# A change to a kernel

A Trainium2 kernel in raw Bass. Each change is traced through the code before it is run; then its result is given, and at the end why.

## The inputs

From the reference program:

~~~python
kernel_name = 'mk_xattn_ffn_d1_seqx_r8_200a4c'
~~~

The reference program's inputs, by name, type and shape:

~~~text
x: float32 [4, 256, 128]
ctx_1024: float32 [4, 256, 128]
L0_ffn_gate_w: float32 [128, 8]
L0_ffn_gate_b: float32 [8]
L0_ffn_w1: float32 [8, 128, 512]
L0_ffn_w3: float32 [8, 128, 512]
L0_ffn_w2: float32 [8, 512, 128]
~~~

## The kernel

This version passes the check below. Parts that the changes do not touch are left out, as marked.

~~~python
from contextlib import ExitStack
import numpy as np
import concourse.bass as bass
from concourse import mybir
P = 128
BATCH, SEQ, D = 4, 256, 128
HEADS, HEAD_DIM = 16, 8
EXPERTS, FFN, TOP_K = 8, 512, 2
EPS = 1e-5
TILES = BATCH * SEQ // P
TPB = SEQ // P
GROUPS = HEADS // 4
ROWS = 32
QK_COLS = 3 * HEAD_DIM
MAX_COL = QK_COLS + 4
VCOLS = HEAD_DIM + 1
VHIGH = 4 * VCOLS
VROWS = 2 * VHIGH
HALF = HEADS // 2
SCORE_COLS = SEQ + P
FT = FFN // P
TOKENS = BATCH * SEQ
CHUNK = 512
CHUNKS = TOKENS // CHUNK
UNITS = 2 * CHUNKS * FT
LAG = 3
def constants():
    def high(a):
        bits = np.ascontiguousarray(a, np.float32).view(np.uint32).astype(np.uint64)
        return ((bits + 0x800) & 0xFFFFF000).astype(np.uint32).view(np.float32)
# ... lines 31 to 44 left out
def build(nc, x, ctx_in, gate_w, gate_b, w1, w3, w2, consts, out, c_dram):
    F32, F32R, BF16 = mybir.dt.float32, mybir.dt.float32r, mybir.dt.bfloat16
    ALU, ACT, AX = mybir.AluOpType, mybir.ActivationFunctionType, mybir.AxisListType
    ds = bass.ds
    with ExitStack() as stack:
        def sb(name, shape, dt=F32):
            return stack.enter_context(nc.sbuf_tensor(name, shape, dt))
        def sem(name):
            return stack.enter_context(nc.semaphore(name))
# ... lines 54 to 65 left out
        w1_sb = sb("w1_sb", [P, EXPERTS * FFN])
        w3_sb = sb("w3_sb", [P, EXPERTS * FFN])
        w2_sb = sb("w2_sb", [P, EXPERTS * FFN])
# ... lines 69 to 90 left out
        x_mid = sb("x_mid", [P, TILES, D])
# ... lines 92 to 103 left out
        wh = [[sb(f"wh{m}_{i}", [P, FFN], F32R) for m in range(3)] for i in range(2)]
        wl = [[sb(f"wl{m}_{i}", [P, FFN], F32R) for m in range(3)] for i in range(2)]
# ... lines 106 to 112 left out
        banks = stack.enter_context(nc.psum_tensor("banks", [P, 8, 512], F32))
        s1 = banks[:, 0:2]
        s2 = [banks[:, 2:4], banks[:, 4:6]]
        pv = banks[:, 6]
        misc = banks[:, 7]
# ... lines 118 to 121 left out
        w_sb = (w1_sb, w3_sb, w2_sb)
        first_s1 = ((s1, banks[:, 5:7]), (banks[:, 2:4], s1), (banks[:, 5:7], s1))
        by_scores = s1[:, :, SCORE_COLS:SCORE_COLS + VROWS]
        in_misc = misc[:, 0:TPB * VROWS].rearrange("p (t c) -> p t c", t=TPB)
        def diagonal(bank):
            return bank.rearrange("p (a b) -> p a b", b=SEQ)[:, :, 0:P]
        const_in = sem("const_in")
        first_in = sem("first_in")
        k_loaded = sem("k_loaded")
        v_loaded = sem("v_loaded")
        rest_in = sem("rest_in")
        gate_in = sem("gate_in")
        w_in = sem("w_in")
        comb_out = sem("comb_out")
        comb_in = [sem(f"comb_in{i}") for i in range(2)]
        out_sem = sem("out_sem")
        dve_chain = sem("dve_chain")
        pool_chain = sem("pool_chain")
        masks_ready = sem("masks_ready")
# ... lines 141 to 152 left out
        q_max_ready = sem("q_max_ready")
        s2_done = [sem(f"s2_done{i}") for i in range(2)]
        exp_done = [sem(f"exp_done{i}") for i in range(2)]
        low_done = [sem(f"low_done{i}") for i in range(2)]
        pv_done = [sem(f"pv_done{i}") for i in range(2)]
        pv_kept = sem("pv_kept")
        pv_turned = [sem(f"pv_turned{i}") for i in range(2)]
        attn_done = [sem(f"attn_done{i}") for i in range(2)]
        x_norm_ready = sem("x_norm_ready")
        x_turned = sem("x_turned")
        xh_ready = sem("xh_ready")
        xl_ready = sem("xl_ready")
        gate_ready = sem("gate_ready")
        logits_done = sem("logits_done")
# ... lines 167 to 171 left out
        w_first_high = sem("w_first_high")
        w_first = sem("w_first")
        w_high = sem("w_high")
# ... lines 175 to 182 left out
        summed = [sem(f"summed{i}") for i in range(2)]
        y_turned = sem("y_turned")
        y_ready = sem("y_ready")
        def after(n):
            return n + 1
        block = stack.enter_context(nc.Block())
        X_PIECES = ((0, 4), (4, 6), (6, 8))
        LAST = BATCH - 1
        PAIRS = EXPERTS // 2
        @block.sync
        def _(sp):
            tiled = lambda a: a.rearrange("(n p) d -> p n d", p=P)
            sp.dma_start(x_in[:, 0:TPB], tiled(x)[:, 0:TPB]).then_inc(first_in, 16)
            sp.dma_start(k_in[:], tiled(ctx_in)[:, 0:TPB]).then_inc(k_loaded, 16)
            sp.dma_start(v_in[:], tiled(ctx_in)[:, 0:TPB]).then_inc(v_loaded, 16)
            sp.dma_start(x_in[:, TPB:], tiled(x)[:, TPB:]).then_inc(rest_in, 16)
            sp.dma_start(gate_sb[:], gate_w).then_inc(gate_in, 16)
            sp.dma_start(bias_sb[:], gate_b.partition_broadcast(P)).then_inc(gate_in, 16)
            for w_sb_, w in ((w1_sb, w1), (w3_sb, w3)):
                sp.dma_start(w_sb_[:].rearrange("p (e f) -> p e f", e=EXPERTS),
                             w.rearrange("e d f -> d e f")).then_inc(w_in, 16)
            sp.dma_start(w2_sb[:].rearrange("p (n d) -> p n d", d=D),
                         w2.rearrange("(n p) d -> p n d", p=P)).then_inc(w_in, 16)
            with sp.Fori(1, BATCH) as b:
                sp.wait_ge(k_nat_ready, b)
                sp.dma_start(k_in[:], tiled(ctx_in)[:, ds(TPB * b, TPB)]).then_inc(k_loaded, 16)
                sp.wait_ge(v_ready[0], b)
                sp.wait_ge(v_ready[1], b)
                sp.dma_start(v_in[:], tiled(ctx_in)[:, ds(TPB * b, TPB)]).then_inc(v_loaded, 16)
            sp.wait_ge(comb_turned, 1)
            for q in range(P // 32):
                sp.dma_start(c_dram[:, 32 * q:32 * q + 32].rearrange("(c i) j -> i c j", i=32),
                             comb_t[32 * q:32 * q + 32, :].rearrange("i (c j) -> i c j", j=32))\
                    .then_inc(comb_out, 16)
            sp.wait_ge(comb_out, 16 * (P // 32))
            rows = c_dram.rearrange("(e n) t -> e (n t)", e=EXPERTS)
            def load_comb(i, e):
                sp.dma_start(comb_all[i][:], rows[ds(e, 1), :].rearrange("a t -> (a t)")
                             .partition_broadcast(P)).then_inc(comb_in[i], 16)
# ... lines 222 to 236 left out
        def _(pe):
            for s in (*pv_done, *pv_turned, up_done, *down_done):
                pe.sem_inc(s, 1)
            def stack_group(g, bank):
                for nat, at in ((q_nat, 0), (k_nat, SEQ)):
                    for t in range(TPB):
                        src = nat[:, t * HEADS + 4 * g:t * HEADS + 4 * g + 4, :]
                        last = nc.tensor.transpose(bank[:, at + t * P:at + (t + 1) * P],
                                                   src.rearrange("p h r -> p (h r)"), ident)
                last.then_inc(stacked, 1)
            def masked(banks_, mask):
                for j in range(2):
                    nc.tensor.matmul(diagonal(banks_[:, j]), cb[:, 0, :],
                                     mask.unsqueeze(1).broadcast_to([P, 2, P]),
                                     start=True, stop=False, skip_group_check=True)
            def rows_of(half, j):
                return slice(ROWS * (2 * half + j), ROWS * (2 * half + j + 1))
            def scores_for_maxima(g, half, s1=s1):
                masked(s1, cb[:, 1, :])
                for j in range(2):
                    q, k = qk_t[rows_of(half, j), g, 0, :], qk_t[rows_of(half, j), g, 1, :]
                    nc.tensor.matmul(s1[:, j, P:P + SEQ], q[:, P:SEQ], k[:, 0:SEQ],
                                     start=False, stop=False, skip_group_check=True)
                for j in range(2):
                    q, k = qk_t[rows_of(half, j), g, 0, :], qk_t[rows_of(half, j), g, 1, :]
                    last = nc.tensor.matmul(s1[:, j, 0:P], q[:, 0:P], k[:, 0:P],
                                            start=False, stop=True, skip_group_check=True)
                last.then_inc(s1_done[half], 1)
            def scores_for_exp(g, half):
                masked(s2[half], cb[:, 2, :])
                for j in range(2):
                    q, k = q_max_t[rows_of(half, j), g, :], qk_t[rows_of(half, j), g, 1, :]
                    nc.tensor.matmul(s2[half][:, j, 0:SEQ], k[:, 0:P], q[:, 0:SEQ],
                                     start=False, stop=False, skip_group_check=True)
                for j in range(2):
                    q, k = q_max_t[rows_of(half, j), g, :], qk_t[rows_of(half, j), g, 1, :]
                    last = nc.tensor.matmul(s2[half][:, j, SEQ:SEQ + P], k[:, P:SEQ], q[:, P:SEQ],
                                            start=False, stop=True, skip_group_check=True)
                last.then_inc(s2_done[half], 1)
# ... lines 276 to 290 left out
            def turn_max():
                for t in range(TPB):
                    last = nc.tensor.transpose(misc[:, t * P:(t + 1) * P],
                                               max_nat[:, t].rearrange("p h r -> p (h r)"), ident)
                last.then_inc(max_turned, 1)
            def turn_values(grp, to):
                for t in range(TPB):
                    for i in range(2):
                        last = nc.tensor.matmul(to[:, t, i * VHIGH:(i + 1) * VHIGH],
                                                o_t[:, 2 * grp + i, t * P:(t + 1) * P], fold,
                                                start=True, stop=True)
                last.then_inc(pv_turned[grp], 1)
            def turn_x(tiles):
                for i, t in enumerate(tiles):
                    last = nc.tensor.transpose(misc[:, i * P:(i + 1) * P], x_norm[:, t, :], ident)
                last.then_inc(x_turned, 1)
# ... lines 307 to 332 left out
            pe.wait_ge(max_done[0], 3)
            pe.wait_ge(stack_kept, GROUPS)
            scores_for_exp(0, 1)
            def sequence(b, last_one):
                for g in range(GROUPS):
                    n = 4 * b + g
                    more = [not last_one or g + ahead < GROUPS for ahead in range(4)]
                    if more[1]:
                        pe.wait_ge(q_max_ready, n + 2)
                        pe.wait_ge(exp_done[0], after(n + 1))
                        scores_for_exp((g + 1) % GROUPS, 0)
                    if more[3]:
                        pe.wait_ge(max_done[1], n + 3)
                        if g == 0:
                            pe.wait_ge(attn_done[1], after(b))
                        pe.wait_ge(stack_kept, n + 4)
                        scores_for_maxima((g + 3) % GROUPS, 0)
                    pe.wait_ge(pv_kept, after(n))
                    if not last_one and g == 2:
                        turn_values(0, by_scores)
                    if last_one and g == 2:
                        pe.wait_ge(xl_ready, 1)
                        turn_values(0, in_misc)
                    if last_one and g == 3:
                        pe.wait_ge(exp_done[0], after(n + 1))
                        pe.wait_ge(w_first, 2)
                        up(0, 0, 0)
                    if g % 2 == 0:
                        pe.wait_ge(v_ready[g // 2], b + 1)
                    pe.wait_ge(low_done[0], n + 1)
                    values(g, 0)
                    if more[2]:
                        pe.wait_ge(max_split, n + 3)
                        pe.wait_ge(stack_kept, GROUPS * BATCH if last_one else n + 4)
                        turn_max()
                    if more[1]:
                        pe.wait_ge(exp_done[1], after(n + 1))
                        scores_for_exp((g + 1) % GROUPS, 1)
                    pe.wait_ge(low_done[1], n + 1)
                    values(g, 1)
                    if more[3]:
                        pe.wait_ge(max_done[0], n + 4)
                        if g == 2:
                            pe.wait_ge(attn_done[0], after(b + 1))
                        scores_for_maxima((g + 3) % GROUPS, 1)
                        if g == GROUPS - 1:
                            pe.wait_ge(pv_kept, after(n + 1))
                            turn_values(1, by_scores)
                    if not last_one:
                        if g == 0:
                            pe.wait_ge(q_nat_ready, b + 2)
                            pe.wait_ge(k_nat_ready, b + 2)
                        pe.wait_ge(q_max_ready, n + 3)
                        stack_group(g, misc)
                    if last_one and g == 1:
                        pe.wait_ge(q_max_ready, n + 3)
                        pe.wait_ge(x_norm_ready, 1)
                        turn_x(range(4))
                    if last_one and g == 2:
                        pe.wait_ge(attn_done[0], after(b + 1))
                        pe.wait_ge(x_norm_ready, 2)
                        turn_x(range(4, 6))
                    if last_one and g == 3:
                        up(1, 0, 0)
                        pe.wait_ge(xl_ready, 2)
                        pe.wait_ge(pv_kept, after(n + 1))
                        turn_values(1, in_misc)
            def gate(tiles):
                for t in tiles:
                    o = misc[:, SEQ + t * EXPERTS:SEQ + (t + 1) * EXPERTS]
                    at = slice(t * P, (t + 1) * P)
                    nc.tensor.matmul(o, xh[:, at], gate_hl[:, 0, :], start=True, stop=False)
                    nc.tensor.matmul(o, xh[:, at], gate_hl[:, 1, :], start=False, stop=False)
                    last = nc.tensor.matmul(o, xl[:, at], gate_hl[:, 0, :], start=False, stop=True)
                return last
            def up(k, base, pair):
                i, c, j = k // (CHUNKS * FT) % 2, k // FT % CHUNKS, k % FT
                n = k % UNITS
                turn = base + k // 2
                if c == 0 and j == 0 and k:
                    pe.wait_ge(w_split[i], after(3 * (pair + k // UNITS - 1 + i) + 1))
                xs = slice(c * CHUNK, (c + 1) * CHUNK)
                js = slice(j * P, (j + 1) * P)
                for m, ps in ((0, g_ps[n % 2]), (1, u_ps[n % 2])):
                    if m == 0:
                        pe.wait_ge(silu_done[n % 2], after(turn))
                    else:
                        if c == 0 and j == 0 and k:
                            pe.wait_ge(w_split[i], after(3 * (pair + k // UNITS - 1 + i) + 2))
                        pe.wait_ge(mul_done[n % 2], after(turn))
                    nc.tensor.matmul(ps, wh[i][m][:, js], xh[:, xs], start=True, stop=False)
                    nc.tensor.matmul(ps, wh[i][m][:, js], xl[:, xs], start=False, stop=False)
                    last = nc.tensor.matmul(ps, wl[i][m][:, js], xh[:, xs], start=False, stop=True)
                last.then_inc(up_done, 1)
            def down(k, pair):
# ... lines 428 to 436 left out
                nc.tensor.matmul(d_ps[c], wh[i][2][:, js], l, start=False, stop=False)
                nc.tensor.matmul(d_ps[c], wl[i][2][:, js], h, start=False,
                                 stop=j == FT - 1).then_inc(down_done[k % 4], 1)
            with pe.Fori(0, LAST) as b:
                sequence(b, False)
            sequence(LAST, True)
            up(2, 0, 0)
            pe.wait_ge(attn_done[1], after(BATCH))
            pe.wait_ge(gate_ready, 1)
            gate(range(6))
            pe.wait_ge(x_norm_ready, 3)
            turn_x(range(6, 8))
            pe.wait_ge(xl_ready, 3)
            gate(range(6, 8)).then_inc(logits_done, 1)
            pe.wait_ge(w_first, 3)
            with pe.Fori(0, PAIRS - 1) as pair:
                for k in range(UNITS):
                    up(k + LAG, UNITS // 2 * pair, pair)
                    down(k, pair)
            pair = PAIRS - 1
# ... lines 457 to 460 left out
            for c in range(CHUNKS):
                pe.wait_ge(summed[c], after(EXPERTS))
                for t in range(CHUNK // P):
                    last = nc.tensor.transpose(banks[:, 6 + c, t * P:(t + 1) * P],
# ... lines 465 to 467 left out
        def _(act):
            for s in (*exp_done, pv_kept, *silu_done):
                act.sem_inc(s, 1)
            act.dma_start(cf[:], consts).then_inc(const_in, 16)
            act.wait_ge(k_loaded, 16)
            k_src = k_in[:].rearrange("p n (h c) -> p (n h) c", c=HEAD_DIM)
            nc.scalar.activation(k_rows[:, :, 2, :].bitcast(F32R), k_src, ACT.Copy)
            nc.scalar.activation(k_rows[:, :, 0, :].bitcast(F32R), k_src, ACT.Copy)
            act.wait_ge(const_in, 16)
            nc.scalar.activation(k_nat[:, :, QK_COLS:ROWS], k_const, ACT.Copy)\
                .then_inc(k_high, 1)
            def keep_stack(g, bank, count):
                act.wait_ge(stacked, count)
                nc.scalar.activation(qk_t[:, g].rearrange("p a t -> p (a t)"), bank,
                                     ACT.Copy).then_inc(stack_kept, 1)
            def exponentials(g, half, n):
                act.wait_ge(s2_done[half], n + 1)
                if not (isinstance(n, int) and n == 0):
                    act.wait_ge(low_done[half], n)
                    act.wait_ge(pv_done[half], after(n - 1))
                src = s2[half][:, :, 0:SCORE_COLS]
                nc.scalar.activation(probs[half][:], src, ACT.Exp)
                nc.scalar.activation(p_high[g % 2][half][:], src, ACT.Exp)\
                    .then_inc(exp_done[half], 1)
            for g, bank in enumerate((misc, banks[:, 2], banks[:, 3], banks[:, 4])):
                keep_stack(g, bank, g + 1)
            for half in range(2):
                exponentials(0, half, 0)
            def keep_sums(g, b, n):
                act.wait_ge(pv_done[1], after(n + 1))
                act.wait_ge(pv_turned[g // 2], after(b))
                nc.scalar.activation(o_t[:, g, :], pv[0:VROWS, 0:SEQ], ACT.Copy)\
                    .then_inc(pv_kept, 1)
            def sequence(b, last_one):
                for g in range(GROUPS):
                    n = 4 * b + g
                    if last_one and g == GROUPS - 1:
                        silu_unit(0, 0)
                        keep_sums(g, b, n)
                        silu_unit(1, 0)
                    elif g == GROUPS - 1:
                        exponentials(g + 1, 0, n + 1)
                        keep_sums(g, b, n)
                        exponentials(g + 1, 1, n + 1)
                    else:
                        exponentials(g + 1, 0, n + 1)
                        exponentials(g + 1, 1, n + 1)
                        keep_sums(g, b, n)
                    if last_one and g < 3:
                        act.wait_ge(w_in, 48)
                        nc.scalar.activation(wh[0][g][:], w_sb[g][:, 0:FFN], ACT.Copy)\
                            .then_inc(w_first_high, 1)
                    if not last_one:
                        keep_stack(g, misc, n + GROUPS + 1)
                    if last_one and g in (1, 2):
                        keep_x(g - 1)
            def keep_x(piece):
                act.wait_ge(x_turned, piece + 1)
                lo, hi = X_PIECES[piece]
                nc.scalar.activation(xh[:, lo * P:hi * P], misc[:, 0:(hi - lo) * P],
                                     ACT.Copy).then_inc(xh_ready, 1)
            def silu_unit(k, pair):
                act.wait_ge(up_done, after(UNITS * pair + k + 1))
                act.wait_ge(mul_done[k % 2], after(UNITS // 2 * pair + k // 2))
                nc.scalar.activation(silu[k % 2][:], g_ps[k % 2], ACT.Silu)\
                    .then_inc(silu_done[k % 2], 1)
            def high_unit(k, pair):
                act.wait_ge(mul_done[k % 2], after(UNITS // 2 * pair + k // 2 + 1))
                act.wait_ge(down_done[k % 4], after(UNITS // 4 * pair + k // 4))
                nc.scalar.activation(hh[k % 4][:], hid[k % 2][:], ACT.Copy)\
                    .then_inc(hh_done[k % 4], 1)
            with act.Fori(0, LAST) as b:
                sequence(b, False)
            sequence(LAST, True)
            high_unit(0, 0)
            keep_x(2)
            act.wait_ge(shifted, 1)
            nc.scalar.activation(prob[:], logits[:], ACT.Exp).then_inc(gate_exp, 1)
            with act.Fori(0, PAIRS - 1) as pair:
                for k in range(UNITS):
                    silu_unit(k + 2, pair)
                    high_unit(k + 1, pair)
# ... lines 550 to 556 left out
        def _(pool):
# ... lines 558 to 560 left out
            def link(ins, base=0):
                pool_steps[0] += 1
                ins.then_inc(pool_chain, 1)
                pool.wait_ge(pool_chain, base + pool_steps[0])
            def none(n):
                return zeros[:, 0:n * HEAD_DIM].rearrange("p (n c) -> p n c", c=HEAD_DIM)
            k_src = k_in[:].rearrange("p n (h c) -> p (n h) c", c=HEAD_DIM)
            def low_keys():
                nc.gpsimd.tensor_tensor(k_rows[:, :, 1, :].bitcast(F32R), k_src,
                                        k_rows[:, :, 0, :], ALU.subtract).then_inc(k_nat_ready, 1)
            def keys(b, base):
                pool.wait_ge(k_loaded, 16 * b + 16)
                nc.gpsimd.tensor_tensor(k_rows[:, :, 2, :].bitcast(F32R), k_src,
                                        none(TPB * HEADS), ALU.add)
                link(nc.gpsimd.tensor_tensor(k_rows[:, :, 0, :].bitcast(F32R), k_src,
                                             none(TPB * HEADS), ALU.add), base)
                low_keys()
            def parts(t, grp, low):
                first = (t * HEADS + grp * HALF) * VROWS + (VHIGH if low else 0)
                flat = v_pad[:, first:first + 4 * (VROWS + VCOLS)]\
                    .rearrange("p (h c) -> p h c", c=VROWS + VCOLS)[:, :, 0:VCOLS]
                flat2 = v_pad[:, first + 4 * VROWS:first + 4 * VROWS + 4 * (VROWS + VCOLS)]\
                    .rearrange("p (h c) -> p h c", c=VROWS + VCOLS)[:, :, 0:VCOLS]
                return flat, flat2
            def value_columns(b, grp, base):
                pool.wait_ge(v_loaded, 16 * b + 16)
                for low in (False, True):
                    for t in range(TPB):
                        for i, dst in enumerate(parts(t, grp, low)):
                            at = (2 * grp + i) * 4 * HEAD_DIM
                            src = v_in[:, t, at:at + 4 * HEAD_DIM]\
                                .rearrange("p (h c) -> p h c", c=HEAD_DIM)
                            if low:
                                last = nc.gpsimd.tensor_tensor(
                                    dst[:, :, 0:HEAD_DIM], src,
                                    parts(t, grp, False)[i][:, :, 0:HEAD_DIM].bitcast(F32),
                                    ALU.subtract)
                            else:
                                last = nc.gpsimd.tensor_tensor(dst[:, :, 0:HEAD_DIM], src,
                                                               none(4), ALU.add)
                    if not low:
                        link(last, base)
                last.then_inc(v_ready[grp], 1)
            def low_probs(g, n):
                pool.wait_ge(exp_done[0], after(n + 1))
                nc.gpsimd.tensor_tensor(p_low[g % 2][0][:], probs[0][:],
                                        p_high[g % 2][0][:].bitcast(F32), ALU.subtract)\
                    .then_inc(low_done[0], 1)
            def inverse_root(tiles, count):
                pool.wait_ge(var_ready, count)
                nc.gpsimd.tensor_tensor(rstd[:, tiles], veps[:, tiles], power[:, tiles], ALU.pow)\
                    .then_inc(rstd_ready, 1)
            nc.gpsimd.memset(power[:], -0.5)
            link(nc.gpsimd.memset(zeros[:], 0.0))
            nc.gpsimd.memset(v_pad[:].bitcast(F32), 0.0).then_inc(pool_chain, 1)
            pool_steps[0] += 1
            inverse_root(slice(0, TPB), 1)
            pool.wait_ge(k_high, 1)
            low_keys()
            pool.wait_ge(pool_chain, 2)
            for t in range(TPB):
                for grp in range(2):
                    for dst in parts(t, grp, False):
                        nc.gpsimd.memset(dst[:, :, HEAD_DIM:VCOLS].bitcast(F32), 1.0)
            value_columns(0, 0, 0)
            low_probs(0, 0)
            value_columns(0, 1, 0)
            inverse_root(slice(TPB, TILES), 2)
            nc.gpsimd.memset(acc[:], 0.0)
            def sequence(b, last_one, base):
                for g in range(GROUPS):
                    n = 4 * b + g
                    if not last_one and g == 0:
                        pool.wait_ge(stacked, n + GROUPS)
                        keys(b + 1, base)
                    if not (last_one and g == GROUPS - 1):
                        low_probs(g + 1, n + 1)
                    if not last_one and g % 2:
                        pool.wait_ge(pv_done[1], after(n + 1))
                        value_columns(b + 1, g // 2, base)
                    if last_one and g == 0:
                        inverse_root(slice(0, TPB * LAST), 3)
                    if last_one and g < 3:
                        pool.wait_ge(w_first_high, g + 1)
                        nc.gpsimd.tensor_tensor(wl[0][g][:], w_sb[g][:, 0:FFN],
                                                wh[0][g][:].bitcast(F32), ALU.subtract)\
                            .then_inc(w_first, 1)
            before = pool_steps[0]
            with pool.Fori(0, LAST) as b:
                pool_steps[0] = before
                sequence(b, False, 3 * b)
            assert pool_steps[0] == before + 3
            sequence(LAST, True, 0)
            inverse_root(slice(TPB * LAST, TILES), 4)
            def low_unit(k, pair):
                pool.wait_ge(hh_done[k % 4], UNITS // 4 * pair + k // 4 + 1)
                pool.wait_ge(down_done[k % 4], after(UNITS // 4 * pair + k // 4))
                nc.gpsimd.tensor_tensor(hl[k % 4][:], hid[k % 2][:], hh[k % 4][:].bitcast(F32),
                                        ALU.subtract).then_inc(hl_done[k % 4], 1)
            def add_chunk(c, count):
                pool.wait_ge(scaled[c], after(count))
                pool.wait_ge(summed[c], after(count - 1))
                nc.gpsimd.tensor_tensor(acc[:, c, :], acc[:, c, :], part[c][:], ALU.add)\
                    .then_inc(summed[c], 1)
            def experts(pair, last_one):
                for k in range(UNITS):
                    if not (last_one and k + LAG + 2 >= UNITS):
                        low_unit(k + LAG + 2, pair)
                    if k % FT == FT - 1:
                        add_chunk(k // FT % CHUNKS, 2 * pair + k // (FT * CHUNKS) + 1)
# ... lines 671 to 676 left out
        def _(dve):
# ... lines 678 to 680 left out
            def link(ins, base=0):
                steps[0] += 1
                ins.then_inc(dve_chain, 1)
                dve.wait_ge(dve_chain, base + steps[0])
# ... lines 685 to 687 left out
            def moments(src, tiles, scale, base):
                for t in tiles:
                    last = nc.vector.bn_stats(bn[:, t, :], src[:, t, :])
                link(last, base)
                for t in tiles:
                    last = nc.vector.bn_aggr(stats[:, 2 * t:2 * t + 2], bn[:, t, :])
                link(last, base)
                at = slice(tiles[0], tiles[-1] + 1)
                nc.vector.tensor_scalar(veps[:, at], var[:, at], EPS, scale, ALU.add, ALU.mult)\
                    .then_inc(var_ready, 1)
# ... lines 698 to 705 left out
            def queries(b_next, base):
                for t in range(TPB):
                    at = TPB * b_next + t
                    last = nc.vector.tensor_scalar(
                        q_norm[:, t, :], x_in[:, ds(at, 1), :].rearrange("p a d -> p (a d)"),
                        stats[:, ds(2 * at, 1)], rstd[:, ds(at, 1)],
                        ALU.subtract, ALU.mult)
                link(last, base)
                src = q_norm[:].rearrange("p n (h c) -> p (n h) c", c=HEAD_DIM)
                rows = q_nat[:, :, 0:QK_COLS].rearrange("p n (r c) -> p n r c", c=HEAD_DIM)
                link(nc.vector.tensor_copy(
                    rows[:, :, 0:2, :].bitcast(F32R),
                    src.unsqueeze(2).broadcast_to([P, TPB * HEADS, 2, HEAD_DIM])), base)
                nc.vector.tensor_tensor(rows[:, :, 2, :].bitcast(F32R), src, rows[:, :, 0, :],
                                        ALU.subtract).then_inc(q_nat_ready, 1)
            def maxima(half, count, s1=s1):
                if half == 0 and not (isinstance(count, int) and count == 1):
                    dve.wait_ge(max_split, count - 1)
                dve.wait_ge(s1_done[half], count)
                hs = slice(2 * half, 2 * half + 2)
                nc.vector.tensor_reduce(neg_max[:, 0, hs], s1[:, :, 0:P], AX.X, ALU.max,
                                        negate=True)
                return nc.vector.tensor_reduce(neg_max[:, 1, hs], s1[:, :, P:P + SEQ], AX.X,
                                               ALU.max, negate=True).then_inc(max_done[half], 1)
            def split_maxima(base, count):
                if not (isinstance(count, int) and count == 1):
                    dve.wait_ge(max_turned, count - 1)
                dve.wait_ge(max_done[0], count)
                dve.wait_ge(max_done[1], count)
                link(nc.vector.tensor_copy(max_nat[:, :, :, MAX_COL].bitcast(F32R), neg_max[:]),
                     base)
                nc.vector.tensor_tensor(max_nat[:, :, :, MAX_COL + 1].bitcast(F32R), neg_max[:],
                                        max_nat[:, :, :, MAX_COL], ALU.subtract)\
                    .then_inc(max_split, 1)
            def place_maxima(g, count):
                dve.wait_ge(max_turned, count)
                dve.wait_ge(stack_kept, count)
                nc.vector.tensor_tensor(q_max_t[:, g, :], misc[:, 0:SEQ],
                                        qk_t[:, g, 0, :].bitcast(F32), ALU.add)\
                    .then_inc(q_max_ready, 1)
            def finish_heads(b, grp, base, turned):
                dve.wait_ge(pv_turned[grp], after(b + 1))
                o = turned.rearrange("p t (h c) -> p t h c", c=VCOLS)
                link(nc.vector.reciprocal(r_den[:], o[:, :, :, HEAD_DIM]), base)
                nc.vector.tensor_tensor(
                    attn[:], o[:, :, :, 0:HEAD_DIM],
                    r_den[:].unsqueeze(3).broadcast_to([P, TPB, HALF, HEAD_DIM]), ALU.mult)\
                    .then_inc(attn_done[grp], 1)
            def add_residual(b, grp):
                dve.wait_ge(attn_done[grp], after(b + 1))
                cols = slice(grp * HALF * HEAD_DIM, (grp + 1) * HALF * HEAD_DIM)
                return nc.vector.tensor_tensor(
                    x_mid[:, ds(TPB * b, TPB), cols], attn[:].rearrange("p t h c -> p t (h c)"),
                    x_in[:, ds(TPB * b, TPB), cols], ALU.add)
            def low_probs(g, n):
                dve.wait_ge(exp_done[1], after(n + 1))
                nc.vector.tensor_tensor(p_low[g % 2][1][:], probs[1][:],
                                        p_high[g % 2][1][:].bitcast(F32), ALU.subtract)\
                    .then_inc(low_done[1], 1)
# ... lines 765 to 774 left out
            def x_mid_normalised(tiles, count):
                dve.wait_ge(rstd_ready, count)
                for t in tiles:
                    last = nc.vector.tensor_scalar(x_norm[:, t, :], x_mid[:, t, :],
                                                   stats[:, 2 * t:2 * t + 1], rstd[:, t:t + 1],
                                                   ALU.subtract, ALU.mult)
                    if t in (3, 5, 7):
                        last.then_inc(x_norm_ready, 1)
            def low_x(piece):
                dve.wait_ge(xh_ready, piece + 1)
                lo, hi = X_PIECES[piece]
                nc.vector.tensor_tensor(xl[:, lo * P:hi * P], misc[:, 0:(hi - lo) * P],
                                        xh[:, lo * P:hi * P].bitcast(F32),
                                        ALU.subtract).then_inc(xl_ready, 1)
            def keep_logits():
                dve.wait_ge(logits_done, 1)
                nc.vector.tensor_tensor(
                    logits[:],
                    misc[:, SEQ:SEQ + TILES * EXPERTS].rearrange("p (t e) -> p t e", e=EXPERTS),
                    bias_sb[:].unsqueeze(1).broadcast_to([P, TILES, EXPERTS]), ALU.add)\
                    .then_inc(logits_kept, 1)
            def sequence(b, last_one, per):
                base = per * b
                for g in range(GROUPS):
                    n = 4 * b + g
                    more = [not last_one or g + ahead < GROUPS for ahead in range(4)]
                    low_probs(g, n)
                    if last_one and g == 2:
                        low_x(0)
                    if last_one and g == 3:
                        low_x(1)
                        multiply(0, 0)
                    if more[3]:
                        if not last_one and g == 2:
                            dve.wait_ge(pv_turned[0], after(b + 1))
                        maxima(0, n + 4)
                    if more[2]:
                        place_maxima((g + 2) % GROUPS, n + 3)
                    if not last_one and g == 0:
                        dve.wait_ge(stacked, 4 * b + GROUPS)
                        queries(b + 1, base)
                    if g >= 2:
                        finish_heads(b, g - 2, base, in_misc if last_one else by_scores)
                    if more[3]:
                        maxima(1, n + 4)
                        split_maxima(base, n + 4)
                    if g >= 2:
                        last = add_residual(b, g - 2)
                    if last_one and g == 0:
                        moments(x_mid, range(TPB * LAST), 1.0, base)
                    if last_one and g == 1:
                        x_mid_normalised(range(TPB * LAST), 3)
                        dve.wait_ge(gate_in, 32)
                        link(nc.vector.tensor_copy(gate_hl[:, 0, :], gate_sb[:]), base)
                        nc.vector.tensor_tensor(gate_hl[:, 1, :], gate_sb[:],
                                                gate_hl[:, 0, :].bitcast(F32),
                                                ALU.subtract).then_inc(gate_ready, 1)
                return last
            def multiply(k, pair):
                dve.wait_ge(silu_done[k % 2], after(UNITS // 2 * pair + k // 2 + 1))
                dve.wait_ge(hl_done[(k - 2) % 4],
                            after(UNITS // 4 * pair + (k - 2) // 4 + 1))
                nc.vector.tensor_tensor(hid[k % 2][:], silu[k % 2][:], u_ps[k % 2], ALU.mult)\
                    .then_inc(mul_done[k % 2], 1)
            before = steps[0]
            PER = 8
            with dve.Fori(0, LAST) as b:
                steps[0] = before
                sequence(b, False, PER)
            assert steps[0] - before == PER, steps[0] - before
            steps[0] = before
            base = PER * LAST
            link(sequence(LAST, True, PER), base)
            moments(x_mid, range(TPB * LAST, TILES), 1.0, base)
            multiply(1, 0)
            x_mid_normalised(range(TPB * LAST, TILES), 4)
            low_x(2)
            keep_logits()
            dve.wait_ge(logits_kept, 1)
            def split_weights(i, m, e, count):
                src = w_sb[m][:, ds(e * FFN, FFN)]
                ins = nc.vector.tensor_copy(wh[i][m][:], src)
                ins.then_inc(w_high, 1)
                dve.wait_ge(w_high, count)
                nc.vector.tensor_tensor(wl[i][m][:], src, wh[i][m][:].bitcast(F32),
                                        ALU.subtract).then_inc(w_split[i], 1)
            link(nc.vector.tensor_reduce(row[:], logits[:], AX.X, ALU.max), base)
            nc.vector.tensor_tensor(logits[:], logits[:],
                                    row[:].unsqueeze(2).broadcast_to([P, TILES, EXPERTS]),
                                    ALU.subtract).then_inc(shifted, 1)
            multiply(2, 0)
            dve.wait_ge(gate_exp, 1)
# ... lines 867 to 885 left out
            def scale(k, pair):
                i, c = k // (CHUNKS * FT), k // FT % CHUNKS
                dve.wait_ge(down_done[k % 4], after(UNITS // 4 * pair + k // 4 + 1))
                dve.wait_ge(comb_in[i], 16 * (pair + 1))
                dve.wait_ge(summed[c], after(2 * pair + i))
                nc.vector.tensor_tensor(part[c][:], d_ps[c],
                                        comb_all[i][:, c * CHUNK:(c + 1) * CHUNK], ALU.mult)\
                    .then_inc(scaled[c], 1)
            def experts(pair, last_one):
                count = 6 * pair
                for k in range(UNITS):
                    if k < 2:
                        dve.wait_ge(up_done, after(UNITS * pair))
                        split_weights(1, k, 2 * pair + 1, count + k + 1)
                    if k == 2:
                        dve.wait_ge(down_done[3], after(UNITS // 4 * pair))
                        split_weights(1, k, 2 * pair + 1, count + k + 1)
                    if not last_one and k in (6, 7):
                        dve.wait_ge(up_done, after(UNITS * pair + UNITS // 2))
                        split_weights(0, k - 6, 2 * pair + 2, count + k - 6 + 4)
                    if not last_one and k == 8:
                        dve.wait_ge(down_done[3], after(UNITS // 4 * pair + UNITS // 8))
                        split_weights(0, k - 6, 2 * pair + 2, count + k - 6 + 4)
                    if not (last_one and k + LAG + 1 >= UNITS):
                        multiply(k + LAG + 1, pair)
                    if k % FT == FT - 1:
                        scale(k, pair)
            for k in range(3, LAG + 1):
                multiply(k, 0)
            with dve.Fori(0, PAIRS - 1) as pair:
                experts(pair, False)
            experts(PAIRS - 1, True)
            half = TILES // 2
            for c in range(CHUNKS):
                dve.wait_ge(y_turned, c + 1)
                nc.vector.tensor_tensor(
# ... lines 922 to 925 left out
_INS = ["x", "ctx_1024", "L0_ffn_gate_w", "L0_ffn_gate_b", "L0_ffn_w1", "L0_ffn_w3", "L0_ffn_w2"]
def kernel(**inputs):
# ... lines 928 to 935 left out
    args = [nc.dram_tensor(name, a.shape, mybir.dt.from_np(a.dtype), kind="ExternalInput").ap()
            for name, a in arrays.items()]
    out = nc.dram_tensor("out", (TOKENS, D), mybir.dt.float32, kind="ExternalOutput").ap()
    c_dram = nc.dram_tensor("c_dram", (EXPERTS * TILES, P), mybir.dt.float32, kind="Internal").ap()
# ... lines 940 to 943 left out
~~~

## The check

Each version is built for the chip and then run in the instruction-level simulator with its race detector on. The run must end, and the outputs must be finite and agree with the reference within bounds. A version can fail by a data race, a semaphore race, a deadlock, NaN or inf, wrong values, a read of memory that it has not written, or a refusal by the build. The simulator fills memory that was never written with NaN and refuses most reads of bytes that still belong to an earlier tile.

## Change 1, to the kernel above

~~~diff
--- before.py
+++ after.py
@@ -131,6 +131,7 @@
         v_loaded = sem("v_loaded")
         rest_in = sem("rest_in")
         gate_in = sem("gate_in")
+        w_first_in = sem("w_first_in")
         w_in = sem("w_in")
         comb_out = sem("comb_out")
         comb_in = [sem(f"comb_in{i}") for i in range(2)]
@@ -186,7 +187,7 @@
         def after(n):
             return n + 1
         block = stack.enter_context(nc.Block())
-        X_PIECES = ((0, 4), (4, 6), (6, 8))
+        X_PIECES = ((0, 4), (4, 8))
         LAST = BATCH - 1
         PAIRS = EXPERTS // 2
         @block.sync
@@ -198,11 +199,13 @@
             sp.dma_start(x_in[:, TPB:], tiled(x)[:, TPB:]).then_inc(rest_in, 16)
             sp.dma_start(gate_sb[:], gate_w).then_inc(gate_in, 16)
             sp.dma_start(bias_sb[:], gate_b.partition_broadcast(P)).then_inc(gate_in, 16)
-            for w_sb_, w in ((w1_sb, w1), (w3_sb, w3)):
-                sp.dma_start(w_sb_[:].rearrange("p (e f) -> p e f", e=EXPERTS),
-                             w.rearrange("e d f -> d e f")).then_inc(w_in, 16)
-            sp.dma_start(w2_sb[:].rearrange("p (n d) -> p n d", d=D),
-                         w2.rearrange("(n p) d -> p n d", p=P)).then_inc(w_in, 16)
+            for experts, signal in ((slice(0, 1), w_first_in), (slice(1, EXPERTS), w_in)):
+                for w_sb_, w in ((w1_sb, w1), (w3_sb, w3)):
+                    sp.dma_start(w_sb_[:].rearrange("p (e f) -> p e f", e=EXPERTS)[:, experts],
+                                 w.rearrange("e d f -> d e f")[:, experts]).then_inc(signal, 16)
+                tiles = slice(experts.start * FT, experts.stop * FT)
+                sp.dma_start(w2_sb[:].rearrange("p (n d) -> p n d", d=D)[:, tiles],
+                             w2.rearrange("(n p) d -> p n d", p=P)[:, tiles]).then_inc(signal, 16)
             with sp.Fori(1, BATCH) as b:
                 sp.wait_ge(k_nat_ready, b)
                 sp.dma_start(k_in[:], tiled(ctx_in)[:, ds(TPB * b, TPB)]).then_inc(k_loaded, 16)
@@ -351,12 +354,8 @@
                     if not last_one and g == 2:
                         turn_values(0, by_scores)
                     if last_one and g == 2:
-                        pe.wait_ge(xl_ready, 1)
+                        pe.wait_ge(q_max_ready, GROUPS * BATCH)
                         turn_values(0, in_misc)
-                    if last_one and g == 3:
-                        pe.wait_ge(exp_done[0], after(n + 1))
-                        pe.wait_ge(w_first, 2)
-                        up(0, 0, 0)
                     if g % 2 == 0:
                         pe.wait_ge(v_ready[g // 2], b + 1)
                     pe.wait_ge(low_done[0], n + 1)
@@ -384,22 +383,13 @@
                             pe.wait_ge(k_nat_ready, b + 2)
                         pe.wait_ge(q_max_ready, n + 3)
                         stack_group(g, misc)
-                    if last_one and g == 1:
-                        pe.wait_ge(q_max_ready, n + 3)
+                    if last_one and g == 2:
+                        pe.wait_ge(attn_done[0], after(b + 1))
                         pe.wait_ge(x_norm_ready, 1)
                         turn_x(range(4))
-                    if last_one and g == 2:
-                        pe.wait_ge(attn_done[0], after(b + 1))
-                        pe.wait_ge(x_norm_ready, 2)
-                        turn_x(range(4, 6))
-                    if last_one and g == 3:
-                        up(1, 0, 0)
-                        pe.wait_ge(xl_ready, 2)
-                        pe.wait_ge(pv_kept, after(n + 1))
-                        turn_values(1, in_misc)
             def gate(tiles):
                 for t in tiles:
-                    o = misc[:, SEQ + t * EXPERTS:SEQ + (t + 1) * EXPERTS]
+                    o = pv[:, t * EXPERTS:(t + 1) * EXPERTS]
                     at = slice(t * P, (t + 1) * P)
                     nc.tensor.matmul(o, xh[:, at], gate_hl[:, 0, :], start=True, stop=False)
                     nc.tensor.matmul(o, xh[:, at], gate_hl[:, 1, :], start=False, stop=False)
@@ -440,14 +430,21 @@
             with pe.Fori(0, LAST) as b:
                 sequence(b, False)
             sequence(LAST, True)
+            pe.wait_ge(w_first, 2)
+            pe.wait_ge(xl_ready, 1)
+            pe.wait_ge(exp_done[0], after(GROUPS * BATCH))
+            up(0, 0, 0)
+            pe.wait_ge(pv_kept, after(GROUPS * BATCH))
+            turn_values(1, in_misc)
+            up(1, 0, 0)
+            pe.wait_ge(gate_ready, 1)
+            gate(range(4))
             up(2, 0, 0)
             pe.wait_ge(attn_done[1], after(BATCH))
-            pe.wait_ge(gate_ready, 1)
-            gate(range(6))
-            pe.wait_ge(x_norm_ready, 3)
-            turn_x(range(6, 8))
-            pe.wait_ge(xl_ready, 3)
-            gate(range(6, 8)).then_inc(logits_done, 1)
+            pe.wait_ge(x_norm_ready, 2)
+            turn_x(range(4, 8))
+            pe.wait_ge(xl_ready, 2)
+            gate(range(4, 8)).then_inc(logits_done, 1)
             pe.wait_ge(w_first, 3)
             with pe.Fori(0, PAIRS - 1) as pair:
                 for k in range(UNITS):
@@ -491,6 +488,10 @@
                     .then_inc(exp_done[half], 1)
             for g, bank in enumerate((misc, banks[:, 2], banks[:, 3], banks[:, 4])):
                 keep_stack(g, bank, g + 1)
+            act.wait_ge(w_first_in, 48)
+            for m in range(3):
+                nc.scalar.activation(wh[0][m][:], w_sb[m][:, 0:FFN], ACT.Copy)\
+                    .then_inc(w_first_high, 1)
             for half in range(2):
                 exponentials(0, half, 0)
             def keep_sums(g, b, n):
@@ -502,9 +503,7 @@
                 for g in range(GROUPS):
                     n = 4 * b + g
                     if last_one and g == GROUPS - 1:
-                        silu_unit(0, 0)
                         keep_sums(g, b, n)
-                        silu_unit(1, 0)
                     elif g == GROUPS - 1:
                         exponentials(g + 1, 0, n + 1)
                         keep_sums(g, b, n)
@@ -513,14 +512,10 @@
                         exponentials(g + 1, 0, n + 1)
                         exponentials(g + 1, 1, n + 1)
                         keep_sums(g, b, n)
-                    if last_one and g < 3:
-                        act.wait_ge(w_in, 48)
-                        nc.scalar.activation(wh[0][g][:], w_sb[g][:, 0:FFN], ACT.Copy)\
-                            .then_inc(w_first_high, 1)
                     if not last_one:
                         keep_stack(g, misc, n + GROUPS + 1)
-                    if last_one and g in (1, 2):
-                        keep_x(g - 1)
+                    if last_one and g == 2:
+                        keep_x(0)
             def keep_x(piece):
                 act.wait_ge(x_turned, piece + 1)
                 lo, hi = X_PIECES[piece]
@@ -539,8 +534,10 @@
             with act.Fori(0, LAST) as b:
                 sequence(b, False)
             sequence(LAST, True)
+            silu_unit(0, 0)
+            silu_unit(1, 0)
             high_unit(0, 0)
-            keep_x(2)
+            keep_x(1)
             act.wait_ge(shifted, 1)
             nc.scalar.activation(prob[:], logits[:], ACT.Exp).then_inc(gate_exp, 1)
             with act.Fori(0, PAIRS - 1) as pair:
@@ -623,6 +620,10 @@
                     for dst in parts(t, grp, False):
                         nc.gpsimd.memset(dst[:, :, HEAD_DIM:VCOLS].bitcast(F32), 1.0)
             value_columns(0, 0, 0)
+            for m in range(3):
+                pool.wait_ge(w_first_high, m + 1)
+                nc.gpsimd.tensor_tensor(wl[0][m][:], w_sb[m][:, 0:FFN],
+                                        wh[0][m][:].bitcast(F32), ALU.subtract).then_inc(w_first, 1)
             low_probs(0, 0)
             value_columns(0, 1, 0)
             inverse_root(slice(TPB, TILES), 2)
@@ -640,11 +641,6 @@
                         value_columns(b + 1, g // 2, base)
                     if last_one and g == 0:
                         inverse_root(slice(0, TPB * LAST), 3)
-                    if last_one and g < 3:
-                        pool.wait_ge(w_first_high, g + 1)
-                        nc.gpsimd.tensor_tensor(wl[0][g][:], w_sb[g][:, 0:FFN],
-                                                wh[0][g][:].bitcast(F32), ALU.subtract)\
-                            .then_inc(w_first, 1)
             before = pool_steps[0]
             with pool.Fori(0, LAST) as b:
                 pool_steps[0] = before
@@ -778,7 +774,7 @@
                     last = nc.vector.tensor_scalar(x_norm[:, t, :], x_mid[:, t, :],
                                                    stats[:, 2 * t:2 * t + 1], rstd[:, t:t + 1],
                                                    ALU.subtract, ALU.mult)
-                    if t in (3, 5, 7):
+                    if t in (3, 7):
                         last.then_inc(x_norm_ready, 1)
             def low_x(piece):
                 dve.wait_ge(xh_ready, piece + 1)
@@ -790,7 +786,7 @@
                 dve.wait_ge(logits_done, 1)
                 nc.vector.tensor_tensor(
                     logits[:],
-                    misc[:, SEQ:SEQ + TILES * EXPERTS].rearrange("p (t e) -> p t e", e=EXPERTS),
+                    pv[:, 0:TILES * EXPERTS].rearrange("p (t e) -> p t e", e=EXPERTS),
                     bias_sb[:].unsqueeze(1).broadcast_to([P, TILES, EXPERTS]), ALU.add)\
                     .then_inc(logits_kept, 1)
             def sequence(b, last_one, per):
@@ -799,11 +795,8 @@
                     n = 4 * b + g
                     more = [not last_one or g + ahead < GROUPS for ahead in range(4)]
                     low_probs(g, n)
-                    if last_one and g == 2:
+                    if last_one and g == 3:
                         low_x(0)
-                    if last_one and g == 3:
-                        low_x(1)
-                        multiply(0, 0)
                     if more[3]:
                         if not last_one and g == 2:
                             dve.wait_ge(pv_turned[0], after(b + 1))
@@ -815,13 +808,14 @@
                         queries(b + 1, base)
                     if g >= 2:
                         finish_heads(b, g - 2, base, in_misc if last_one else by_scores)
+                    if last_one and g == 0:
+                        dve.wait_ge(q_max_ready, n + 3)
+                        moments(x_mid, range(TPB * LAST), 1.0, base)
                     if more[3]:
                         maxima(1, n + 4)
                         split_maxima(base, n + 4)
                     if g >= 2:
                         last = add_residual(b, g - 2)
-                    if last_one and g == 0:
-                        moments(x_mid, range(TPB * LAST), 1.0, base)
                     if last_one and g == 1:
                         x_mid_normalised(range(TPB * LAST), 3)
                         dve.wait_ge(gate_in, 32)
@@ -846,9 +840,10 @@
             base = PER * LAST
             link(sequence(LAST, True, PER), base)
             moments(x_mid, range(TPB * LAST, TILES), 1.0, base)
+            multiply(0, 0)
+            x_mid_normalised(range(TPB * LAST, TILES), 4)
             multiply(1, 0)
-            x_mid_normalised(range(TPB * LAST, TILES), 4)
-            low_x(2)
+            low_x(1)
             keep_logits()
             dve.wait_ge(logits_kept, 1)
             def split_weights(i, m, e, count):
~~~

### Trace

1. Diff, in order.
   - New semaphore `w_first_in`.
   - `X_PIECES` goes from three pieces to `((0, 4), (4, 8))`.
   - SP splits the weight loads: expert 0 signals `w_first_in`, experts 1 to 7 signal `w_in`.
   - PE: `turn_values(0, in_misc)` waits on `q_max_ready` 16; `up(0)`, `up(1)` and `turn_values(1, in_misc)` move after the sequence; `turn_x` now has two calls; `gate` writes `pv` (bank 6) instead of `misc`.
   - ACT: the three `wh[0]` copies move before the first exponentials; the `w_in` wait goes; `silu_unit(0)` and `silu_unit(1)` move later; `keep_x` has two pieces.
   - Pool: the `wl[0]` subtractions move before `low_probs(0, 0)`.
   - DVE: `x_norm_ready` at t = 3 and 7; `low_x`, `multiply` and `moments` move; `keep_logits` reads `pv`.

2. Load ranges. `slice(0, 1)` covers w1 and w3 columns 0 to 511. For w2, `tiles` is 0:4, also columns 0 to 511. The second round is experts 1:8, with w2 tiles 4:32, columns 512 to 4095. Both sides of each copy have equal shapes. `w_first_in` gets 3 × 16 = 48, and ACT's `act.wait_ge(w_first_in, 48)` is the full sum. The Trainium skill's DMA page says only the full count proves that data landed, and 48 is full, so expert 0 is covered.

3. Do the early splits deadlock? ACT waits on loads that SP issues with no wait in front. It then increments `w_first_high` to 1, 2, 3, and Pool waits on m + 1 after `value_columns(0, 0, 0)`. Pool's `low_probs(0, 0)` comes later and needs `exp_done[0]`, which ACT raises after its copies. There is no loop. Pool's three new instructions use no `link`, so `pool_steps` and its assert of `before + 3` hold. `w_first` ends at 3, matching PE's waits on 2 and 3.

4. Who orders the DMAs for experts 1 to 7 before their readers? The old line was `act.wait_ge(w_in, 48)`. It reached DVE through `w_first_high`, Pool's `w_first`, PE's `up` and `up_done`. The diff deletes that line. Its replacement names `w_first_in`, which the second set of DMAs does not increment.

5. First reader: `split_weights(1, 0, 2 * pair + 1, ...)` at pair 0 reads `w_sb[0][:, ds(512, 512)]`, written by the w1 DMA of experts 1:8. Its waits are `up_done` >= 1, which PE's opening `sem_inc` alone satisfies, and `w_high` for its second instruction. Earlier DVE waits lead to `w_first`, whose source is now `w_first_in`. At k = 2 `down_done[3]` >= 1 is also an initial value. In the middle trip, pair 1 reads experts 3 and 4; in the last, pair 3 reads expert 7. No printed wait names `w_in` in any of them.

6. Could another edge order it? SP's later DMAs (`k_in`, `v_in`) signal their own semaphores. The Trainium skill's DMA page says that completion is not FIFO per issuing engine and that placing DMAs on one queue is no substitute for a semaphore wait. SP's comb transfers also come later on the queue, and DVE first waits on `comb_in` in `scale`, after the first `split_weights` calls. Lines 867 to 885 of DVE's body are left out; nothing printed shows a wait there. The read likely stays unordered on the printed code.

7. PE, last batch (n = 12 to 15). At g = 2 `q_max_ready` >= 16 comes from `place_maxima(3, 16)` on DVE at g = 1, so misc has been read before `turn_values(0, in_misc)`. `turn_x(range(4))` waits for `attn_done[0]` >= 5, from `finish_heads(3, 0)` at DVE's g = 2. `x_norm_ready` 1 comes from t = 3. ACT's `keep_x(0)` follows `keep_sums(2)`, and DVE's `low_x(0)` at g = 3 needs `xh_ready` 1. PE's `xl_ready` 1 then frees misc for `turn_values(1)`. No cycle appears.

8. After the sequence. `exp_done[0]` starts at 1 and gets 16, so 17 is reachable. `pv_kept` 17 likewise follows `keep_sums` at n = 15, so `o_t` is complete and bank 6 is read before `gate(range(4))`. `up(2)` needs `silu_done[0]` 2 and `mul_done[0]` 2, given by `silu_unit(0)` and `multiply(0)`. DVE reaches `multiply(0)` after `finish_heads(3, 1)`, whose `pv_turned[1]` 5 comes before `up(2)` on PE. This chain closes.

9. Second x piece. `x_norm_ready` 2 follows t = 7, after tiles 4 and 5 on the same queue. `attn_done[1]` 5 frees misc, then `keep_x(1)` and `low_x(1)` give `xl_ready` 2. `up` units 0 to 3 use columns 0 to 511, covered by piece 0; unit 4 comes after `xl_ready` 2.

10. DVE `moments` at g = 0 waits `q_max_ready` 15, raised by `place_maxima(2, 15)` just ahead of it, issued after the last `add_residual` of b = 2. The `link` numbers follow trace order, so moving two links before `split_maxima` leaves each target reachable.

11. Logits in bank 6: is there a collision with `d_ps`? The definition of `d_ps` is in lines 118 to 121, left out, as is the start of `down`. `down(0)` could depend on nothing after `keep_logits`, so this depends on which bank `d_ps[0]` is; it stays open and carries little weight. Each gate group finishes before the next `start=True`, so cleared bits harm no open sum.

12. Weighing. The handshakes of the moved attention and FFN work close by count. What stays open is the w1, w3 and w2 load of experts 1 to 7: three DMAs raise `w_in`, the only printed wait on it is removed, and DVE reads those bytes in `split_weights`. The race detector would report unordered accesses to SBUF even where the load is early in time. The reservation is a wait in the omitted DVE lines; on the printed lines a data race is the forecast.

Verdict before the run: it fails with a data race (chance of passing: 39 in 100).

### Result

The version failed with a data race.

~~~text
RaceCondition: Single-core race (core 0)
READ(w2_sb) without proper synchronization with prior op WRITE(w2_sb) that updates w_in to 48, but this READ only waited on w_in >= 32.
Prior Instruction I-63 :  SP DMACopy out=[dt.float32@w2_sb_set+512:[[4096, 128], [128, 28], [1, 128]]] in=[dt.float32@in_L0_ffn_w2_set+65536:[[512, 32], [16384, 28], [1, 512]]] queue=qSPDynamicHW mode=Copy oob_is_err=True cce_op=AluOpType.bypass single_packet=False dst_dge_shape=(262144, 4, 512, 28, 1048576, 32, 0, 1) ant_dge_precooked=False  update:S[w_in]+=16
Current Instruction I-2331 : DVE TensorCopy out=[dt.float32r@wh2_1_set:[[512, 128], [1, 512]]] in=[dt.float32@w2_sb_set:R[DVE_tmp_2332][[4096, 128], [1, 512]]]  update:S[w_high]++1
~~~

## Trying a fix

Steps 4 and 5 found this fault. At k == 2 the DVE copy into `wh2_1` reads `w2_sb`; the message shows `w_in` counted only to 32, while the third load brings 48. Step 5's reads need one full wait, before the expert loop.

~~~diff
--- before.py
+++ after.py
@@ -908,4 +908,5 @@
             for k in range(3, LAG + 1):
                 multiply(k, 0)
+            dve.wait_ge(w_in, 48)
             with dve.Fori(0, PAIRS - 1) as pair:
                 experts(pair, False)
~~~

Three DMAs raise `w_in` to exactly 48, so the wait covers w1, w3 and w2 of experts 1 to 7 before any printed `split_weights` call. SP issues them without a preceding wait, so no deadlock follows. Expert 0 keeps its early signal. The open risk is the unprinted bank of `d_ps[0]` against the logits in `pv`; `multiply(4)` follows `down(0)` and precedes the failing read, which makes a hidden clash there less likely. Chance of passing: 87 in 100.

The patched version passed the check.

The run confirms that a full count of `w_in` before the expert loop ends the reported race; the patched version was not run on a chip. It cures the fault and keeps expert 0's early signal. The bank of `d_ps[0]` stays unprinted.

## Why change 1 failed

The rule is the code's own count, three loads of 16, plus the Trainium skill's DMA page: a full increment alone proves landed data, and DMAs of one issuing engine need not complete in order.

Before the change, ACT's wait for all three loads protected the DVE reads through `w_first_high`, Pool's `w_first`, PE's `up` and ACT's `silu_done`. In the failing version no wait on `w_in` holds DVE back until the w2 load has landed.

The trace in hindsight. Step 4 decided the case and holds, though its chain leaves out a link: before `k` = 0 the order reaches DVE by `silu_done`, since DVE's first wait on `up_done` is met by the initial value, as step 5 says. Step 5 took the w1 read at `k` = 0 as the first exposed one, while the run reported the w2 read. Steps 5, 6 and 12 rested partly on left-out lines, a reservation that steps 6 and 12 stated. The patched version passes with one added wait, so step 11's doubt over bank 6 and the handshakes of steps 7 to 10 raise no failure in the simulator.

To carry over. When a load is split over two semaphores and an early reader moves to the first, list the later readers that relied on the old wait through other engines, and check that each reader of bytes loaded under the second is still ordered, by its own wait or through another engine, after the second's full sum.
